# A change to a kernel

A Trainium2 kernel in raw Bass. Each change is traced through the code before it is run; then its result is given, and at the end why.

## The inputs

From the reference program:

~~~python
kernel_name = 'mk_gnn_resnorm_d1_gnn_r8_727a1e'
~~~

The reference program's inputs, by name, type and shape:

~~~text
x: float32 [12500, 128]
src: int32 [212500]
dst: int32 [212500]
edge_attr_16: float32 [212500, 16]
L0_gnn_ee_w1: float32 [16, 128]
L0_gnn_ee_b1: float32 [128]
L0_gnn_ee_g1: float32 [128]
L0_gnn_ee_bb1: float32 [128]
L0_gnn_ee_w2: float32 [128, 128]
L0_gnn_ee_b2: float32 [128]
L0_gnn_mlp_w1: float32 [128, 128]
L0_gnn_mlp_b1: float32 [128]
L0_gnn_mlp_g1: float32 [128]
L0_gnn_mlp_bb1: float32 [128]
L0_gnn_mlp_w2: float32 [128, 128]
L0_gnn_mlp_b2: float32 [128]
L0_gnn_mlp_g2: float32 [128]
L0_gnn_mlp_bb2: float32 [128]
~~~

## The kernel

This version passes the check below. Parts that the changes do not touch are left out, as marked.

~~~python
from contextlib import ExitStack
import numpy as np
import concourse.bass as bass
from concourse import mybir
F32, F32R, I32, BF16 = mybir.dt.float32, mybir.dt.float32r, mybir.dt.int32, mybir.dt.bfloat16
ALU = mybir.AluOpType
ACT = mybir.ActivationFunctionType
AX_X = mybir.AxisListType.X
P = 128
N, E, D, ED = 12500, 212500, 128, 16
EPS = 1e-5
GROUP_TILES = 8
GROUP_EDGES = GROUP_TILES * P
# ... lines 14 to 19 stand in the diff
SPLITS = 3
BLOCKS = 100
LIST = 20
LISTS = BLOCKS // LIST
LIST_COLS = LIST * NARROW
GATHER = (6, 5, 5, 5)
STREAMS = len(GATHER)
GATHER_AT = (0, 6, 11, 16, 21)
DENSE = 11
SETS = (DENSE + 1) // 2
MATCHES = ((0, 4), (4, 8), (8, DENSE))
PACKS_AT = (0, 4, 8, 11, 14, 17, LIST)
MIXED_TILES = GATHER_AT[-1] + DENSE
ROUNDS_ALL = -(-N // NARROW)
NT = -(-(N + WINDOW) // 32) * 32
NO_NODE = 1 << 20
PAIR = 2
PARTS = 4
BODY = 4
BODIES = GROUPS // BODY
# ... lines 40 to 48 left out
PER = 4
MIXED = TILES // MIXED_TILES
MIXED_BODIES = MIXED // 2
# ... lines 52 to 57 stand in the diff
BASES = DENSE_AT + MIXED * DENSE
RING = 3
GAP = 7712
STRIDE = NT + GAP
# ... lines 62 to 65 left out
def wait(engine, semaphore, value):
    if isinstance(value, int) and value <= 0:
        return
    engine.wait_ge(semaphore, value)
def build(nc, a):
    with ExitStack() as ctx:
        def sb(name, shape, dt=F32):
            return ctx.enter_context(nc.sbuf_tensor(name, shape, dt))
        def sem(name):
            return ctx.enter_context(nc.semaphore(name))
        table = sb("table", [P, 2, STRIDE])
        flat = table[:].rearrange("p k n -> p (k n)")
        taken = [NT, STRIDE + NT]
        def carve(k, cols, parts=P):
            taken[k] += cols
            assert taken[k] <= (k + 1) * STRIDE
            return flat[0:parts, taken[k] - cols:taken[k]]
# ... lines 83 to 87 left out
        column_sums = carve(0, 1)
        gram1 = carve(0, ED)
        gram = carve(0, P)
# ... lines 91 to 97 stand in the diff
        src_low = flat[:, NT:NT + DENSE * MIXED]
        assert NT + DENSE * MIXED <= SPLIT_AT
        h_split = flat[:, SPLIT_AT:SPLIT_AT + BLOCKS * SPLITS * D // 2].bitcast(BF16)
        rows = carve(1, 4 * GROUP_TILES * D).rearrange("p (s n) -> p s n", s=4)
# ... lines 102 to 107 stand in the diff
        near_rows = carve(1, GATHER_AT[-1] * D).rearrange("p (t d) -> p t d", d=D)
        low_match = carve(1, 2 * DENSE * P // 2).bitcast(BF16).rearrange("p (v t n) -> p v t n", v=2, t=DENSE)
        near_onehot = carve(1, 2 * GATHER[0] * NEAR).rearrange("p (s t w) -> p s t w", s=2, w=NEAR)
# ... lines 111 to 114 left out
        rel = sb("rel", [P, ALL_TILES])
# ... lines 116 to 120 left out
        ones_bf = sb("ones_bf", [P, P], BF16)
# ... lines 122 to 129 left out
        colvec = sb("colvec", [P, 7])
        mean_row = sb("mean_row", [1, ED])
        mean_col = sb("mean_col", [ED, 1])
# ... lines 133 to 146 stand in the diff
        counts = counts_even[:], counts_odd
        list_from = sb("list_from_sb", [P, LISTS])
        keys = sb("keys", [P, 2, LISTS, DENSE])
# ... lines 150 to 153 left out
        iota = summed[:, 0, 0:WINDOW]
        quarters = summed[:, 0, 0:D]
        key = summed[:].rearrange("p k n -> p (k n)")[:, D:D + DENSE * MIXED]
        ln = sb("ln", [P, 8 * PER * 3])
        center = sb("center_sb", [P, P])
        src_dense = spare[:, 2 * DENSE * MIXED:3 * DENSE * MIXED].bitcast(I32)
# ... lines 160 to 177 stand in the diff
        with nc.Block() as block:
            @block.sync
            def _(sp):
# ... lines 181 to 184 left out
                def reload(s, i):
                    sp.wait_ge(gram_done, i * GRAM_SLOTS + (s + 1 - GRAM_SLOTS))
# ... lines 187 to 189 left out
                sp.dma_start(table[0:MIXED, 1, 0:MIXED_EDGES].bitcast(I32), a["dst_mixed"]).then_inc(groups_in, 16)
                sp.dma_start(dst_i, a["dst_tiles"]).then_inc(dst_in, 16)
# ... lines 192 to 197 left out
            def _(act):
# ... lines 199 to 207 left out
                for k, n in enumerate(("ee_b2", "mlp_b1", "mlp_g1", "mlp_bb1", "mlp_b2", "mlp_g2", "mlp_bb2")):
                    act.dma_start(colvec[:, k:k + 1], a[n].rearrange("(d o) -> d o", o=1)).then_inc(weights_in, 16)
# ... lines 210 to 238 stand in the diff
                pool.memset(ones_bf[:], 1.0).then_inc(cleared, 1)
                pool.memset(table[:, 0, 0:NT], 0.0).then_inc(cleared, 1)
                pool.wait_ge(base_ready, 2)
                pool.memset(table[:, 1, 0:NT], 0.0).then_inc(cleared, 1)
            @block.tensor
            def _(pe):
                def gram_slot(n, s, i):
                    pe.wait_ge(gram_in[s], 16 * (i + 1))
                    for b in range(GRAM_BLOCKS):
                        mm = pe.matmul(ps[:, 0, 0:P + 1], gram_rows[:, s, b, 0:P], gram_rows[:, s, b, :],
                                       start=(n == 0 and b == 0), stop=True, skip_group_check=True)
                    mm.then_inc(gram_done, 1)
                pe.wait_ge(ones_set, 1)
                for s in range(GRAM_SLOTS):
                    gram_slot(s, s, 0)
                with pe.Fori(1, GRAM_BODIES) as i:
                    for s in range(GRAM_SLOTS):
# ... lines 256 to 263 stand in the diff
                pe.wait_ge(weights_in, 16 * WEIGHTS)
                pe.matmul(ps[0:1, 1, 0:ED], column_sums, fold[:], start=True, stop=True)
# ... lines 266 to 277 left out
                pe.matmul(ps[:, 0, 0:1], ee_shift[0:1, :], ones[0:1, 0:1], start=True, stop=True).then_inc(pe_step, 1)
            @block.vector
            def _(dve):
                steps = [0]
                def link(ins):
                    steps[0] += 1
                    ins.then_inc(step, 1)
# ... lines 285 to 316 stand in the diff
                dve.tensor_scalar(wide[:, 2:3], wide[:, 1:2], -1.0, 1.0, ALU.mult, ALU.add).then_inc(spread, 1)
# ... lines 318 to 336 stand in the diff
                link(dve.tensor_copy(column_sums, ps[:, 0, P:P + 1]))
                dve.wait_ge(pe_step, 1)
# ... lines 339 to 343 left out
                link(dve.tensor_tensor(cov[:], cov1[:], ps[0:ED, 5, 0:ED], ALU.subtract))
                dve.wait_ge(pe_step, 3)
# ... lines 346 to 352 stand in the diff
                link(dve.tensor_tensor(bnrow[:, 2, :], ps[:, 7, D:2 * D], rowvec[:, 0, :], ALU.add))
                link(dve.tensor_tensor(bnrow[:, 3, :], rowvec[:, 0, :], bnrow[:, 2, :], ALU.subtract))
# ... lines 355 to 360 left out
                link(dve.tensor_scalar(ee_w1high, ee_w1f, low_rows[:, 1:2], None, ALU.mult))
                dve.tensor_tensor(ee_w1parts[:], ee_w1f, ee_w1high.bitcast(F32), ALU.subtract)
# ... lines 363 to 371 stand in the diff
            sem(n) for n in ("matched", "listed", "list_kept", "packed", "splits_summed", "folded", "dense_added", "keyed",
# ... lines 373 to 379 stand in the diff
        def open_round(windows):
            with nc.Block() as block:
                @block.gpsimd
                def _(pool):
                    for s in round_sems:
                        pool.sem_clear(s)
                @block.vector
                def _(dve):
                    at = 0
                    for first, last, views, width in windows:
                        dve.tensor_scalar(base_i[:, at:at + last - first], base[0:1, first:last], float(width), float(N),
                                          ALU.add, ALU.min)
                        for view in views:
                            dve.tensor_scalar(view, view, -float(width), None, ALU.add)
# ... lines 394 to 439 stand in the diff
                    def load(i, s):
                        for part in range(PARTS):
                            sp.dma_start(ea[part * PAIR * ED:(part + 1) * PAIR * ED, s, :],
                                         a["edges_t"][:, bass.ds((i * 2 + s) * 2 * GROUP_COLS, 2 * GROUP_COLS)]
                                         ).then_inc(ea_in[s], 16)
                    load(0, 0)
                    load(0, 1)
                    with sp.Fori(1, BODIES) as i:
                        for s in range(2):
                            sp.wait_ge(parts_done, i * BODY + (2 * s - 2))
                            load(i, s)
                @block.scalar
                def _(act):
                    def high(i, u):
                        if u % 2 == 0:
                            act.wait_ge(ea_in[u // 2], 16 * PARTS * (i + 1))
# ... lines 456 to 466 stand in the diff
                        wait(pool, features_done, i * BODY + (u - 1))
                        pool.wait_ge(high_done, i * BODY + u + 1)
# ... lines 469 to 484 stand in the diff
                        body(i)
                    body(BODIES - 1, last=True)
                @block.tensor
                def _(pe):
                    def features(g, u):
                        wait(pe, clamped, g - 1)
                        pe.wait_ge(parts_done, g + 1)
                        for pair in range(GROUP_TILES // PAIR):
                            mm = pe.matmul(ps[:, 2 * (u % 2) + pair // 2, (pair % 2) * PAIR * D:(pair % 2 + 1) * PAIR * D],
                                           ea_parts[:, u % 2, pair * P:(pair + 1) * P], ee_w1parts[:],
# ... lines 495 to 525 stand in the diff
        dense_rel = in_units[:, :, GATHER_AT[-1]:]
        x_in, h_out = ([sem(f"{n}{s}") for s in range(4)] for n in ("x_in", "h_out"))
        nodes_in, wide_iota_in, bits = sem("nodes_in"), sem("wide_iota_in"), sem("bits")
        projected, h_half, h_ready, h_kept, turned, h_copied = (
            sem(n) for n in ("projected", "h_half", "h_ready", "h_kept", "turned", "h_copied"))
        high_kept, rest_ready, mid_kept, low_kept = (
            sem(n) for n in ("high_kept", "rest_ready", "mid_kept", "low_kept"))
# ... lines 533 to 539 left out
        def over_chunks(engine, step_of, slots=2):
# ... lines 541 to 569 left out
        with nc.Block() as block:
            @block.sync
            def _(sp):
                def load(c, s, n):
                    wait(sp, h_ready, c - 3)
                    sp.dma_start(stage_x[:, s % 4, 0:n], a["x_t"][:, bass.ds(c * CHUNK, n)]).then_inc(x_in[s % 4], 16)
# ... lines 576 to 578 left out
                sp.dma_start(wide_iota, a["iota"]).then_inc(wide_iota_in, 16)
# ... lines 580 to 583 left out
            def _(pe):
                def project(c, s, n):
                    wait(pe, h_half, c - 3)
                    pe.matmul(ps[:, s % 4, 0:n], ee_w2[:], table[:, 0, bass.ds(c * CHUNK, n)], start=True, stop=True
                              ).then_inc(projected, 1)
                def turn_h(c, s, n):
                    pe.wait_ge(h_ready, c + 1)
                    pe.wait_ge(edge_made, 2)
                    wait(pe, high_kept, c - 3)
                    wait(pe, rest_ready, c - 3)
                    turn(pe, 4 + s % 4, staged_h[:, s % 4, :], CHUNK).then_inc(turned, 1)
                pe.matmul(ps[:, 7, 0:1], ee_w2[:], shift_col[:], start=True, stop=True).then_inc(edge_made, 1)
                lagging(pe, [project, between, turn_h], slots=8)
            @block.vector
            def _(dve):
                def combine(c, s, n):
                    dve.wait_ge(projected, c + 1)
                    wait(dve, turned, c - 3)
                    wait(dve, h_kept, c - 3)
# ... lines 603 to 612 left out
                def rest(c, s, n):
                    dve.wait_ge(high_kept, c + 1)
                    wait(dve, low_kept, c - 3)
                    dve.tensor_tensor(in_blocks(rests[s % 4]), in_blocks(ps[:, 4 + s % 4, :]), splits_of(c, 0),
# ... lines 617 to 626 stand in the diff
                dense_base = base[:, DENSE_AT:].rearrange("p (s t) -> p s t", t=DENSE)
                for j in range(STREAMS):
# ... lines 629 to 646 left out
            def _(act):
                def keep(c, s, n):
                    act.wait_ge(h_ready, c + 1)
                    act.copy(table[:, 0, bass.ds(c * CHUNK, n)], staged_h[:, s % 4, 0:n]).then_inc(h_kept, 1)
                def copy_rows(c, s, n):
                    act.wait_ge(turned, c + 1)
                    wait(act, h_out[s % 4], uses(c, s % 4, 4))
                    act.copy(staged_rows[:, s % 4, :], ps[:, 4 + s % 4, :]).then_inc(h_copied, 1)
                    act.copy(splits_of(c, 0), in_blocks(ps[:, 4 + s % 4, :])).then_inc(high_kept, 1)
                lagging(act, [keep, between, copy_rows], slots=8)
        LIST_BANKS, PACK_BANKS = (1, 2, 3), (5, 7)
# ... lines 658 to 664 left out
        with nc.Fori(0, rounds):
            open_round([(GROUPS, SPAN_AT, gathered_rel, NEAR),
                        (SPAN_AT, DENSE_AT, [dense_rel], NARROW)])
            with nc.Block() as block:
# ... lines 669 to 681 left out
                def _(pool):
# ... lines 683 to 690 left out
                    def body(i):
                        for v in range(2):
                            pool.wait_ge(idx_in[v], 16 * (i + 1))
                            for u in range(STREAMS):
                                gather((i * 2 + v) * STREAMS + u, u, v)
# ... lines 696 to 699 left out
                def _(pe):
                    def list_set(s, v, c, k):
# ... lines 702 to 704 left out
                        for t in set_of(k):
                            mm = pe.matmul(ps[:, LIST_BANKS[p % RING], (t % 2) * LIST_COLS:(t % 2 + 1) * LIST_COLS],
                                           low_match[:, v, t, :], match[:, t, :], start=True, stop=True)
                        mm.then_inc(listed, 1)
                    def pack(s, v, c, k):
# ... lines 710 to 714 left out
                        for b in range(PACKS_AT[k], PACKS_AT[k + 1]):
                            j = c * LIST + b
                            mm = pe.matmul(ps[:, PACK_BANKS[v], 0:SPLITS * D], counts[(v * LISTS + c) % 2][:, b, :],
# ... lines 718 to 721 left out
                    def sums(s, u):
# ... lines 723 to 726 left out
                        for t in range(GATHER[u]):
                            mm = pe.matmul(ps[:, 4 + 2 * (u % 2), 0:NEAR], near_rows[:, GATHER_AT[u] + t, :],
# ... lines 729 to 734 left out
                    def body(i, first=False, last=False):
                        for v in range(2):
                            s = i * 2 + v
                            late = 1 if last and v else 0
                            for c in range(LISTS):
                                for k in range(SETS):
                                    list_set(s, v, c, k)
                                    if c:
                                        pack(s, v, c - 1, k)
                                    elif not (first and v == 0):
                                        pack(s - 1, 1 - v, LISTS - 1, k)
                                if late <= c < STREAMS:
                                    sums(s, c - late)
                                if c == 1 and not (first and v == 0):
                                    fold(s - 1, 1 - v)
# ... lines 750 to 758 left out
                def _(act):
# ... lines 760 to 769 left out
                    def body(i):
                        for v in range(2):
                            for c in range(LISTS):
                                for k in range(SETS):
                                    keep_set(i * 2 + v, v, c, k)
# ... lines 775 to 807 left out
                    def add_window(s, u, denses):
                        g = s * STREAMS + u
                        at = dve.value_load(base_i[0:1, bass.ds(g, 1)], min_val=0, max_val=N)
                        dve.wait_ge(sums_done, g + 1)
                        wait(dve, added, g)
                        wait(dve, dense_added, denses)
                        here = table[:, 0, bass.ds(at, NEAR)]
                        dve.tensor_tensor(here, here, ps[:, 4 + 2 * (u % 2), 0:NEAR], ALU.add).then_inc(added, 1)
# ... lines 816 to 852 left out
                    def body(i, first=False, last=False):
                        for v in range(2):
                            unit(i * 2 + v, v, first and v == 0, last and v == 1)
# ... lines 856 to 897 left out
        made, stats, ready, bn_root = ([sem(f"{n}{k}") for k in range(2)]
# ... lines 899 to 965 left out
        with nc.Block() as block:
# ... lines 967 to 989 left out
            def _(pe):
                def center_rows(c, s, n):
                    pe.wait_ge(residual, c + 1)
                    wait(pe, normed, c - (BANKS - 1))
                    for k in range(PER):
                        mm = pe.matmul(ps[0:n // PER, s, k * D:(k + 1) * D], summed[:, s % 2, k:n:PER], center[:],
# ... lines 996 to 1020 left out
            def _(act):
                def relu(c, s, n):
                    wait(act, residual, c - 3)
                    act.activation(staged_relu[:, s % 4, 0:n], y2[:, bass.ds(c * CHUNK, n)], ACT.Relu,
                                   bias=bn_col[:, 1, 3:4], scale=bn_col[:, 1, 1:2]).then_inc(relu2, 1)
                def square(c, s, n):
                    q = n // PER
                    act.wait_ge(centered, c + 1)
                    wait(act, measured, c - 3)
# ... lines 1030 to 1036 left out
def kernel(x, src, dst, edge_attr_16, L0_gnn_ee_w1, L0_gnn_ee_b1, L0_gnn_ee_g1, L0_gnn_ee_bb1, L0_gnn_ee_w2,
# ... lines 1038 to 1041 left out
    def laid(v):
        return np.ascontiguousarray(v)
    padded = TILES * P
    x, src, dst, edges = (np.asarray(v) for v in (x, src, dst, edge_attr_16))
    src_p = np.zeros(padded, src.dtype)
    src_p[:E] = src
    dst_p = np.full(padded, NO_NODE, dst.dtype)
# ... lines 1049 to 1055 stand in the diff
    w1bd = np.zeros((PARTS, PAIR, ED, PAIR, D), w1.dtype)
    for q in range(PAIR):
        w1bd[:, q, :, q] = w1
# ... lines 1059 to 1061 left out
    eye = np.eye(P, dtype=np.float32)
    arrays = {
        "x": laid(x), "x_t": laid(x.T),
# ... lines 1065 to 1071 stand in the diff
                        .reshape(PAIR * ED, TILES // PAIR * P)),
        "ee_w1bd": laid(w1bd.reshape(P, PAIR * D)), "low_rows": laid(low.reshape(P, 2)),
        "ee_w1": laid(w1), "ee_w2": laid(L0_gnn_ee_w2),
# ... lines 1075 to 1079 left out
        "ident": eye, "center": laid(eye - np.float32(1.0 / D)), "iota": laid(np.tile(np.arange(LIST_COLS, dtype=np.float32), (P, 1))),
        "block_mask": laid(np.kron(np.eye(P // ED, dtype=np.float32), np.ones((ED, ED), np.float32))),
        "fold": laid(np.tile(np.eye(ED, dtype=np.float32), (P // ED, 1))),
# ... lines 1083 to 1090 left out
~~~

## The check

Each version is built for the chip and then run in the instruction-level simulator with its race detector on. The run must end, and the outputs must be finite and agree with the reference within bounds. A version can fail by a data race, a semaphore race, a deadlock, NaN or inf, wrong values, a read of memory that it has not written, or a refusal by the build. The simulator fills memory that was never written with NaN and refuses most reads of bytes that still belong to an earlier tile. The race detector takes semaphore waits and drains, with what follows from them, as order. Queue order serves between TensorE's matmuls and transposes, except in the row-tile case below; on another engine it does not order a compute instruction's write after an earlier compute instruction's read, whatever the distance. It also counts as data races, when nothing orders them, two engines on one PSUM bank and 32-partition quadrant, reads included; two matmuls from different row tiles of one tiling mode into one bank and quadrant; and two Pool instructions in which different Q7 cores both read or both write the same 16 partitions, the cores being counted from each operand's start partition. A wait on an engine's compute instruction covers its earlier compute instructions. Most reads of SBUF or PSUM bytes last written under another tensor's name are refused, padding included.

## Change 1, to the kernel above

~~~diff
--- before.py
+++ after.py
@@ -14,6 +14,8 @@
 GROUPS = -(-E // GROUP_EDGES)
 TILES = GROUPS * GROUP_TILES
 WINDOW = 96
+SLIM = 16
+QUARTERS = 4
 NEAR = 64
 NARROW = 11
 SPAN = 104
@@ -52,6 +54,8 @@
 NEAR_GROUPS = STREAMS * MIXED
 MIXED_EDGES = MIXED_TILES * P
 ROW_GROUPS = MIXED_TILES // GROUP_TILES
+GROUP_SETS = GROUP_TILES // QUARTERS
+ROW_ENDS = MIXED_TILES + ROW_GROUPS + STREAMS + 1
 ALL_TILES = TILES
 SPAN_AT = GROUPS + NEAR_GROUPS
 DENSE_AT = SPAN_AT + MIXED
@@ -91,7 +95,9 @@
         rowvec = carve(0, 3 * D).rearrange("p (k d) -> p k d", k=3)
         bnrow = carve(0, 5 * D).rearrange("p (k d) -> p k d", k=5)
         block_mask = carve(0, P)
-        dst_i = carve(0, ALL_TILES).bitcast(I32)
+        tile_base = carve(0, ALL_TILES)
+        dst_i = tile_base.bitcast(I32)
+        group_place = carve(0, GROUPS * GROUP_SETS)
         ones = carve(0, P)
         ee_shift = carve(0, D)
         ee_w1 = carve(0, D, ED)
@@ -102,6 +108,12 @@
         onehot = carve(1, 2 * GROUP_TILES * WINDOW).rearrange("p (s t w) -> p s t w", s=2, w=WINDOW)
         stage_x = carve(1, 4 * CHUNK).rearrange("p (s n) -> p s n", s=4)
         spare = stage_x.rearrange("p s n -> p (s n)")
+        taken[1] = STRIDE + NT
+        edge_rows = carve(1, 2 * GROUP_TILES * (D + 1)).rearrange("p (s t w) -> p s t w", s=2, w=D + 1)
+        slim_onehot = carve(1, 2 * GROUP_TILES * SLIM).rearrange("p (s t w) -> p s t w", s=2, w=SLIM)
+        tile_sums = carve(1, 2 * GROUP_SETS * D).rearrange("p (s k d) -> p s k d", s=2, d=D)
+        tile_counts = carve(1, 2 * GROUP_SETS * P // 2).bitcast(BF16).rearrange("p (s k d) -> p s k d", s=2, d=P)
+        group_placing = carve(1, 2 * GROUP_SETS * WINDOW).rearrange("p (s k w) -> p s k w", s=2, w=WINDOW)
         taken[1] = STRIDE + NT
         gram_rows = carve(1, GRAM_SLOTS * GRAM_BLOCKS * (P + 1)).rearrange("p (s b w) -> p s b w", s=GRAM_SLOTS, w=P + 1)
         taken[1] = STRIDE + NT
@@ -133,14 +145,13 @@
         cov = sb("cov", [ED, ED])
         cov1 = sb("cov1", [ED, ED])
         prod = sb("prod", [ED, 2, D])
-        least = sb("least", [MIXED, ROW_GROUPS])
-        most = sb("most", [MIXED, ROW_GROUPS])
-        least_mixed = sb("least_mixed", [MIXED, STREAMS + DENSE + 1])
-        most_mixed = sb("most_mixed", [MIXED, STREAMS + DENSE + 1])
+        least = sb("least", [MIXED, ROW_ENDS])
+        most = sb("most", [MIXED, ROW_ENDS])
+        turned_ends = sb("turned_ends", [MIXED, QUARTERS, MIXED_TILES // QUARTERS])
         base = sb("base", [P, BASES])
         base_i = sb("base_i", [1, max(GROUPS, DENSE_AT - GROUPS)], I32)
         place = sb("place", [P, MIXED])
-        place_col = sb("place_col_sb", [P, 1])
+        place_col = sb("place_col_sb", [P, 2])
         wide = sb("wide", [P, 4])
         rounds_i = sb("rounds_i", [1, 1], I32)
         counts_even = sb("counts_even", [P, LIST, P], BF16)
@@ -160,18 +171,19 @@
         ln_squares, ln_root, ln_rstd = (ln[:, m * 8 * PER:(m + 1) * 8 * PER].rearrange("p (s k) -> p s k", s=8) for m in range(3))
         bits_of = [spare[:, k * DENSE * MIXED:(k + 1) * DENSE * MIXED].bitcast(I32) for k in range(2)]
         counts_flat = counts_even[:].rearrange("p b w -> p (b w)")
-        halves = counts_flat[:, 0:2 * (GROUP_TILES // 2) * WINDOW].rearrange("p (s t w) -> p s t w", s=2, w=WINDOW)
         rests = [summed[:, 0, :], summed[:, 1, :], counts_flat[:, 0:2 * CHUNK].bitcast(F32),
                  counts_flat[:, 2 * CHUNK:4 * CHUNK].bitcast(F32)]
         ps = ctx.enter_context(nc.psum_tensor("ps", [P, 8, 512], F32))
         base_dram = nc.dram_tensor("base_scratch", (BASES,), F32, kind="Internal").ap()
+        tiles_dram = nc.dram_tensor("tiles_scratch", (MIXED * MIXED_TILES,), F32, kind="Internal").ap()
+        quarters_dram = nc.dram_tensor("quarters_scratch", (QUARTERS, GROUPS * GROUP_SETS), F32, kind="Internal").ap()
         turned_dram = nc.dram_tensor("base_turned", (DENSE, MIXED), F32, kind="Internal").ap()
         h_dram = nc.dram_tensor("h_scratch", (N, D), F32, kind="Internal").ap()
         weights_in, dst_in, groups_in, base_out, base_in = (
             sem(n) for n in ("weights_in", "dst_in", "groups_in", "base_out", "base_in"))
         gram_in = [sem(f"gram_in{s}") for s in range(GRAM_SLOTS)]
-        gram_done, ones_set, wide_ready, edge_made, ends, place_in = (
-            sem(n) for n in ("gram_done", "ones_set", "wide_ready", "edge_made", "ends", "place_in"))
+        gram_done, ones_set, wide_ready, edge_made, ends, place_in, tile_in = (
+            sem(n) for n in ("gram_done", "ones_set", "wide_ready", "edge_made", "ends", "place_in", "tile_in"))
         base_ready, step, pe_step, cleared = sem("base_ready"), sem("step"), sem("pe_step"), sem("cleared")
         root_ready, spread = sem("root_ready"), sem("spread")
         WEIGHTS = 16 + 7
@@ -210,29 +222,43 @@
                 act.wait_ge(cleared, 1)
                 act.activation(act_warm[:], eps[:], ACT.Sqrt)
                 act.wait_ge(base_ready, 1)
-                act.dma_start(base_dram[0:GROUPS].rearrange("(r j) -> r j", j=ROW_GROUPS), least[:]).then_inc(base_out, 16)
-                act.dma_start(base_dram[GROUPS:SPAN_AT].rearrange("(r j) -> r j", j=STREAMS), least_mixed[:, 0:STREAMS]
+                at = MIXED_TILES
+                act.dma_start(base_dram[0:GROUPS].rearrange("(r j) -> r j", j=ROW_GROUPS), least[:, at:at + ROW_GROUPS]
                               ).then_inc(base_out, 16)
-                act.dma_start(base_dram[SPAN_AT:DENSE_AT].rearrange("(r o) -> r o", o=1), least_mixed[:, STREAMS + DENSE:]
+                at += ROW_GROUPS
+                act.dma_start(base_dram[GROUPS:SPAN_AT].rearrange("(r j) -> r j", j=STREAMS), least[:, at:at + STREAMS]
+                              ).then_inc(base_out, 16)
+                at += STREAMS
+                act.dma_start(base_dram[SPAN_AT:DENSE_AT].rearrange("(r o) -> r o", o=1), least[:, at:at + 1]
                               ).then_inc(base_out, 16)
                 act.dma_start(base_dram[DENSE_AT:BASES].rearrange("(r t) -> r t", t=DENSE),
-                              least_mixed[:, STREAMS:STREAMS + DENSE]).then_inc(base_out, 16)
+                              least[:, GATHER_AT[-1]:MIXED_TILES]).then_inc(base_out, 16)
+                act.dma_start(tiles_dram.rearrange("(r t) -> r t", t=MIXED_TILES), least[:, 0:MIXED_TILES]
+                              ).then_inc(base_out, 16)
+                act.dma_start(quarters_dram.rearrange("q (r i) -> r q i", r=MIXED), turned_ends[:]).then_inc(base_out, 16)
                 for t in range(DENSE):
                     act.dma_start(turned_dram[t, :].rearrange("(r o) -> r o", o=1),
-                                  least_mixed[:, STREAMS + t:STREAMS + t + 1]).then_inc(base_out, 16)
-                act.wait_ge(base_out, 16 * (4 + DENSE))
+                                  least[:, GATHER_AT[-1] + t:GATHER_AT[-1] + t + 1]).then_inc(base_out, 16)
+                act.wait_ge(base_out, 16 * (6 + DENSE))
                 act.dma_start(base[:], base_dram.rearrange("(o g) -> o g", o=1).broadcast_to([P, BASES])
                               ).then_inc(base_in, 16)
-                act.wait_ge(ones_set, 2)
+                act.wait_ge(ones_set, 3)
+                for q in range(QUARTERS):
+                    act.dma_start(group_place[32 * q:32 * q + SLIM, :],
+                                  quarters_dram[q:q + 1, :].broadcast_to([SLIM, GROUPS * GROUP_SETS])).then_inc(place_in, 16)
                 for t in range(DENSE):
                     act.dma_start(place[t * NARROW:(t + 1) * NARROW, :],
                                   turned_dram[t:t + 1, :].broadcast_to([NARROW, MIXED])).then_inc(place_in, 16)
+                act.wait_ge(spread, 1)
+                act.dma_start(tile_base, tiles_dram.rearrange("(o t) -> o t", o=1).broadcast_to([P, ALL_TILES])
+                              ).then_inc(tile_in, 16)
                 act.wait_ge(pe_step, 4)
                 act.activation(bnrow[:, 2, :], ps[:, 7, 0:D], ACT.Sqrt, bias=eps[:]).then_inc(root_ready, 1)
             @block.gpsimd
             def _(pool):
                 pool.memset(gram_rows[:, :, :, P:], 1.0).then_inc(ones_set, 1)
                 pool.memset(place[:], 0.0).then_inc(ones_set, 1)
+                pool.memset(group_place, 0.0).then_inc(ones_set, 1)
                 pool.memset(eps[:], EPS).then_inc(cleared, 1)
                 pool.memset(ones, 1.0).then_inc(cleared, 1)
                 pool.memset(wide[:], 0.0).then_inc(cleared, 1)
@@ -256,8 +282,7 @@
                         gram_slot(None, s, i)
                 pe.wait_ge(cleared, 2)
                 pe.wait_ge(spread, 3)
-                pe.matmul(ps[:, 6, 0:1], ones, wide[:, 0:1], start=True, stop=False)
-                pe.matmul(ps[:, 6, 0:1], ones, wide[:, 3:4], start=False, stop=True).then_inc(wide_ready, 1)
+                pe.matmul(ps[:, 6, 0:1], ones, wide[:, 0:1], start=True, stop=True).then_inc(wide_ready, 1)
                 for s in range(GRAM_REST):
                     gram_slot(None, s, GRAM_BODIES)
                 pe.wait_ge(step, 2)
@@ -285,32 +310,35 @@
                     dve.wait_ge(step, steps[0])
                 dve.wait_ge(groups_in, 16)
                 mixed = table[0:MIXED, 1, 0:MIXED_EDGES].bitcast(I32)
-                for k, (op, near, far) in enumerate(((ALU.min, least, least_mixed), (ALU.max, most, most_mixed))):
-                    dve.tensor_reduce(near[:], mixed.rearrange("r (j e) -> r j e", j=ROW_GROUPS), AX_X, op)
-                    for j in range(STREAMS):
-                        dve.tensor_reduce(far[:, j:j + 1], mixed[:, GATHER_AT[j] * P:GATHER_AT[j + 1] * P], AX_X, op)
-                    dve.tensor_reduce(far[:, STREAMS:STREAMS + DENSE],
-                                      mixed[:, GATHER_AT[-1] * P:].rearrange("r (t e) -> r t e", t=DENSE), AX_X, op
+                for k, (op, far) in enumerate(((ALU.min, least), (ALU.max, most))):
+                    dve.tensor_reduce(far[:, 0:MIXED_TILES], mixed.rearrange("r (t e) -> r t e", e=P), AX_X, op
                                       ).then_inc(ends, 1)
                     dve.wait_ge(ends, k + 1)
-                    dve.tensor_reduce(far[:, STREAMS + DENSE:], far[:, STREAMS:STREAMS + DENSE], AX_X, op
+                    at = MIXED_TILES
+                    dve.tensor_reduce(far[:, at:at + ROW_GROUPS],
+                                      far[:, 0:MIXED_TILES].rearrange("r (j t) -> r j t", j=ROW_GROUPS), AX_X, op)
+                    at += ROW_GROUPS
+                    for j in range(STREAMS):
+                        dve.tensor_reduce(far[:, at + j:at + j + 1], far[:, GATHER_AT[j]:GATHER_AT[j + 1]], AX_X, op)
+                    at += STREAMS
+                    if k == 0:
+                        dve.tensor_copy(turned_ends[:], far[:, 0:MIXED_TILES].rearrange("r (i q) -> r q i", q=QUARTERS))
+                    dve.tensor_reduce(far[:, at:at + 1], far[:, GATHER_AT[-1]:MIXED_TILES], AX_X, op
                                       ).then_inc(base_ready, 1)
                 dve.wait_ge(dst_in, 16)
                 dve.wait_ge(base_ready, 2)
                 dve.tensor_tensor(most[:], most[:], least[:], ALU.subtract)
-                dve.tensor_tensor(most_mixed[:], most_mixed[:], least_mixed[:], ALU.subtract)
                 dve.tensor_copy(rel[:], dst_i).then_inc(spread, 1)
                 dve.wait_ge(spread, 1)
-                dve.tensor_scalar(most[:], most[:], float(WINDOW), None, ALU.is_ge)
-                dve.tensor_scalar(most_mixed[:, 0:STREAMS], most_mixed[:, 0:STREAMS], float(NEAR), None, ALU.is_ge)
-                dve.tensor_scalar(most_mixed[:, STREAMS + DENSE:], most_mixed[:, STREAMS + DENSE:], float(SPAN), None,
-                                  ALU.is_ge)
-                dve.tensor_scalar(most_mixed[:, STREAMS:STREAMS + DENSE], most_mixed[:, STREAMS:STREAMS + DENSE],
-                                  float(NARROW), None, ALU.is_ge).then_inc(spread, 1)
+                at = 0
+                for last, width in ((GATHER_AT[-1], SLIM), (MIXED_TILES, NARROW), (MIXED_TILES + ROW_GROUPS, WINDOW),
+                                    (ROW_ENDS - 1, NEAR), (ROW_ENDS, SPAN)):
+                    ins = dve.tensor_scalar(most[:, at:last], most[:, at:last], float(width), None, ALU.is_ge)
+                    at = last
+                ins.then_inc(spread, 1)
                 dve.wait_ge(cleared, 3)
                 dve.wait_ge(spread, 2)
-                dve.tensor_reduce(wide[0:MIXED, 0:1], most[:], AX_X, ALU.max)
-                dve.tensor_reduce(wide[0:MIXED, 3:4], most_mixed[:], AX_X, ALU.max).then_inc(spread, 1)
+                dve.tensor_reduce(wide[0:MIXED, 0:1], most[:], AX_X, ALU.max).then_inc(spread, 1)
                 dve.wait_ge(wide_ready, 1)
                 dve.tensor_scalar(wide[:, 1:2], ps[:, 6, 0:1], 0.5, None, ALU.is_ge).then_inc(spread, 1)
                 dve.wait_ge(spread, 4)
@@ -318,19 +346,23 @@
                 dve.tensor_scalar(rounds_i[:], wide[0:1, 1:2], float(ROUNDS_ALL - 1), 1.0, ALU.mult, ALU.add)
                 dve.wait_ge(base_in, 16)
                 dve.wait_ge(spread, 5)
-                dve.wait_ge(place_in, 16 * DENSE)
+                dve.wait_ge(place_in, 16 * (DENSE + QUARTERS))
                 dve.wait_ge(weights_in, 16 * WEIGHTS)
+                by_group = group_place.rearrange("p (g k) -> p g k", k=GROUP_SETS)
+                dve.tensor_tensor(by_group, by_group, base[:, 0:GROUPS].unsqueeze(2).broadcast_to([P, GROUPS, GROUP_SETS]),
+                                  ALU.subtract)
                 dve.tensor_tensor(place[:], place[:], base[:, SPAN_AT:DENSE_AT], ALU.subtract).then_inc(spread, 1)
                 dve.wait_ge(spread, 6)
+                dve.tensor_scalar(group_place, group_place, wide[:, 2:3], place_col[:, 1:2], ALU.mult, ALU.add)
                 dve.tensor_scalar(place[:], place[:], wide[:, 2:3], place_col[:, 0:1], ALU.mult, ALU.add)
-                for first, last, width in ((SPAN_AT, BASES, NARROW), (GROUPS, SPAN_AT, NEAR), (0, GROUPS, WINDOW)):
-                    ins = dve.tensor_scalar(base[:, first:last], base[:, first:last], wide[:, 2:3], float(width),
-                                            ALU.mult, ALU.subtract)
-                ins.then_inc(spread, 1)
+                for first, last, width in ((SPAN_AT, BASES, NARROW), (GROUPS, SPAN_AT, NEAR), (0, GROUPS, SLIM)):
+                    dve.tensor_scalar(base[:, first:last], base[:, first:last], wide[:, 2:3], float(width),
+                                      ALU.mult, ALU.subtract)
+                dve.wait_ge(tile_in, 16)
+                dve.tensor_scalar(tile_base, tile_base, wide[:, 2:3], float(SLIM), ALU.mult, ALU.subtract
+                                  ).then_inc(spread, 1)
                 dve.wait_ge(spread, 7)
-                in_groups = rel[:, 0:TILES].rearrange("p (g t) -> p g t", t=GROUP_TILES)
-                dve.tensor_tensor(in_groups, in_groups,
-                                  base[:, 0:GROUPS].unsqueeze(2).broadcast_to([P, GROUPS, GROUP_TILES]), ALU.subtract)
+                dve.tensor_tensor(rel[:], rel[:], tile_base, ALU.subtract)
                 dve.wait_ge(gram_done, GRAM_LOADS)
                 dve.wait_ge(weights_in, 16 * WEIGHTS)
                 link(dve.tensor_tensor(gram, ps[:, 0, 0:P], block_mask, ALU.mult))
@@ -346,7 +378,6 @@
                 link(dve.tensor_tensor(prod[:, 0, :], ps[0:ED, 6, 0:D], ee_w1, ALU.mult))
                 link(dve.tensor_scalar(prod[:, 1, :], ee_w1, mean_col[:, 0:1], None, ALU.mult))
                 dve.wait_ge(pe_step, 4)
-                dve.tensor_copy(ps[:, 5, 0:WINDOW], iota)
                 dve.wait_ge(root_ready, 1)
                 link(dve.reciprocal(bnrow[:, 0, :], bnrow[:, 2, :]))
                 link(dve.tensor_tensor(bnrow[:, 1, :], bnrow[:, 0, :], rowvec[:, 1, :], ALU.mult))
@@ -363,9 +394,9 @@
                 dve.wait_ge(pe_step, 5)
                 link(dve.tensor_copy(shift_col[:], ps[:, 0, 0:1]))
         ea_in = [sem("ea_in0"), sem("ea_in1")]
-        high_done, parts_done, features_done, clamped, onehot_done, sums_done, added, halved = (
+        high_done, parts_done, features_done, clamped, onehot_done, sums_done, added, sums_kept, placed = (
             sem(n) for n in ("high_done", "parts_done", "features_done", "clamped", "onehot_done", "sums_done", "added",
-                             "halved"))
+                             "sums_kept", "placed"))
         idx_in = [sem("idx_in0"), sem("idx_in1")]
         src_in = sem("src_in")
         matched, listed, list_kept, packed, splits_summed, folded, dense_added, keyed, prepared, padded_counts = (
@@ -373,7 +404,7 @@
                              "prepared", "padded_counts"))
         gathering = sem("gathering")
         gathered = [sem(f"gathered{s}") for s in range(4)]
-        round_sems = [*ea_in, high_done, parts_done, features_done, clamped, onehot_done, sums_done, added, halved,
+        round_sems = [*ea_in, high_done, parts_done, features_done, clamped, onehot_done, sums_done, added, sums_kept, placed,
                       matched, listed, list_kept, packed, splits_summed, folded, dense_added, keyed, prepared,
                       padded_counts,
                       src_in, *idx_in, gathering, *gathered]
@@ -394,46 +425,60 @@
                         at += last - first
         def move_base(dve, first, last, width):
             dve.tensor_scalar(base[:, first:last], base[:, first:last], float(width), None, ALU.add)
+        def sums_bank(u):
+            return ps[:, 4 + 2 * (u % 2), 0:GROUP_SETS * (D + 1)].rearrange("p (k w) -> p k w", w=D + 1)
+        def folded_at(u):
+            return ps[:, 5 + 2 * (u % 2), 0:2 * WINDOW].rearrange("p (k w) -> p k w", k=2)
         def window_sums(dve):
-            nodes = ps[:, 5, 0:WINDOW]
+            nodes = iota[:, 0:SLIM]
             def make_onehot(g, u):
                 wait(dve, sums_done, g - 1)
-                dve.tensor_tensor(onehot[:, u % 2],
-                                  nodes.unsqueeze(1).broadcast_to([P, GROUP_TILES, WINDOW]),
+                dve.tensor_tensor(slim_onehot[:, u % 2],
+                                  nodes.unsqueeze(1).broadcast_to([P, GROUP_TILES, SLIM]),
                                   rel[:, bass.ds(g * GROUP_TILES, GROUP_TILES)].unsqueeze(2)
-                                  .broadcast_to([P, GROUP_TILES, WINDOW]), ALU.is_equal).then_inc(onehot_done, 1)
+                                  .broadcast_to([P, GROUP_TILES, SLIM]), ALU.is_equal).then_inc(onehot_done, 1)
             def clamp(g, u):
                 dve.wait_ge(features_done, g + 1)
                 wait(dve, sums_done, g - 1)
                 b = 2 * (u % 2)
-                dve.tensor_tensor(rows[:, u % 2, :].rearrange("p (t d) -> p t d", d=D),
+                dve.tensor_tensor(edge_rows[:, u % 2, :, 0:D],
                                   ps[:, b:b + 2, :].rearrange("p b (t d) -> p (b t) d", d=D),
                                   ee_negshift[:].unsqueeze(1).broadcast_to([P, GROUP_TILES, D]), ALU.max
                                   ).then_inc(clamped, 1)
             def add_window(g, u):
                 at = dve.value_load(base_i[0:1, bass.ds(g, 1)], min_val=0, max_val=NT - WINDOW)
-                dve.wait_ge(sums_done, g + 1)
+                dve.wait_ge(folded, g + 1)
                 wait(dve, added, g)
                 here = table[:, 0:2, bass.ds(at, WINDOW)]
-                made = ps[:, 4 + 2 * (u % 2), 0:2 * WINDOW].rearrange("p (k w) -> p k w", k=2)
-                dve.tensor_tensor(here, here, made, ALU.add
-                                  ).then_inc(added, 1)
-            def body(i, last=False):
+                dve.tensor_tensor(here, here, folded_at(u), ALU.add).then_inc(added, 1)
+            def place_groups(g, u):
+                wait(dve, folded, g - 1)
+                dve.tensor_tensor(group_placing[:, u % 2],
+                                  iota.unsqueeze(1).broadcast_to([P, GROUP_SETS, WINDOW]),
+                                  group_place[:, bass.ds(g * GROUP_SETS, GROUP_SETS)].unsqueeze(2)
+                                  .broadcast_to([P, GROUP_SETS, WINDOW]), ALU.is_equal).then_inc(placed, 1)
+            def body(i, first=False, last=False):
                 for u in range(BODY):
                     if not (last and u == BODY - 1):
                         make_onehot(i * BODY + u + 1, u + 1)
                         clamp(i * BODY + u + 1, u + 1)
-                    add_window(i * BODY + u, u)
+                    place_groups(i * BODY + u, u)
+                    if not (first and u == 0):
+                        add_window(i * BODY + u - 1, u - 1)
+            dve.memset(edge_rows[:, :, :, D:], 1.0)
+            for u in range(2):
+                dve.memset(sums_bank(u), 0.0)
             make_onehot(0, 0)
             clamp(0, 0)
-            body(0)
+            body(0, first=True)
             with dve.Fori(1, BODIES - 1) as i:
                 body(i)
             body(BODIES - 1, last=True)
+            add_window(GROUPS - 1, BODY - 1)
         nc.all_engine_barrier()
         rounds = nc.values_load(rounds_i[0:1, 0:1], min_val=1, max_val=ROUNDS_ALL)
         with nc.Fori(0, rounds):
-            open_round([(0, GROUPS, [rel[:, 0:TILES]], WINDOW)])
+            open_round([(0, GROUPS, [rel[:, 0:TILES]], SLIM)])
             with nc.Block() as block:
                 @block.sync
                 def _(sp):
@@ -456,11 +501,24 @@
                         wait(act, parts_done, i * BODY + (u - 1))
                         act.activation(ea_high[:, u % 2, :], ea[:, u // 2, (u % 2) * GROUP_COLS:(u % 2 + 1) * GROUP_COLS],
                                        ACT.Copy, scale=low_rows[:, 0:1]).then_inc(high_done, 1)
-                    for u in range(BODY):
-                        high(0, u)
-                    with act.Fori(1, BODIES) as i:
+                    def keep_sums(g, u):
+                        act.wait_ge(sums_done, g + 1)
+                        wait(act, folded, g - 1)
+                        act.copy(tile_counts[:, u % 2], sums_bank(u)[:, :, D:].broadcast_to([P, GROUP_SETS, P]))
+                        act.copy(tile_sums[:, u % 2], sums_bank(u)[:, :, 0:D]).then_inc(sums_kept, 1)
+                    def body(i, last=False):
                         for u in range(BODY):
-                            high(i, u)
+                            if u < 2:
+                                high(i, u + 2)
+                            elif not last:
+                                high(i + 1, u - 2)
+                            keep_sums(i * BODY + u, u)
+                    high(0, 0)
+                    high(0, 1)
+                    body(0)
+                    with act.Fori(1, BODIES - 1) as i:
+                        body(i)
+                    body(BODIES - 1, last=True)
                 @block.gpsimd
                 def _(pool):
                     def split(i, u):
@@ -469,16 +527,11 @@
                         pool.tensor_tensor(ea_parts[:, u % 2, :],
                                            ea[:, u // 2, (u % 2) * GROUP_COLS:(u % 2 + 1) * GROUP_COLS],
                                            ea_high[:, u % 2, :].bitcast(F32), ALU.subtract).then_inc(parts_done, 1)
-                    def halve(i, u):
-                        pool.wait_ge(onehot_done, i * BODY + u + 1)
-                        wait(pool, sums_done, i * BODY + (u - 1))
-                        pool.tensor_tensor(halves[:, u % 2], onehot[:, u % 2, 0:GROUP_TILES // 2],
-                                           onehot[:, u % 2, GROUP_TILES // 2:], ALU.add).then_inc(halved, 1)
                     def body(i, last=False):
                         for u in range(BODY):
                             if not (last and u == BODY - 1):
                                 split(i if u < BODY - 1 else i + 1, (u + 1) % BODY)
-                            halve(i, u)
+                    pool.tensor_scalar(tile_base, tile_base, float(SLIM), None, ALU.add)
                     split(0, 0)
                     body(0)
                     with pool.Fori(1, BODIES - 1) as i:
@@ -495,31 +548,43 @@
                                            start=True, stop=True)
                         mm.then_inc(features_done, 1)
                     def sums(g, u):
-                        wait(pe, added, g - 1)
+                        wait(pe, sums_kept, g - 1)
                         pe.wait_ge(onehot_done, g + 1)
-                        pe.wait_ge(halved, g + 1)
-                        for t in range(GROUP_TILES // 2):
-                            pe.matmul(ps[:, 4 + 2 * (u % 2), WINDOW:2 * WINDOW], ones_bf[:], halves[:, u % 2, t, :],
-                                      start=(t == 0), stop=(t == GROUP_TILES // 2 - 1))
                         pe.wait_ge(clamped, g + 1)
                         for t in range(GROUP_TILES):
-                            mm = pe.matmul(ps[:, 4 + 2 * (u % 2), 0:WINDOW], rows[:, u % 2, t * D:(t + 1) * D],
-                                           onehot[:, u % 2, t, :], start=(t == 0), stop=(t == GROUP_TILES - 1))
+                            q = t % QUARTERS
+                            mm = pe.matmul(sums_bank(u)[32 * q:32 * q + SLIM, t // QUARTERS, :], slim_onehot[:, u % 2, t, :],
+                                           edge_rows[:, u % 2, t, :], start=True, stop=True, tile_position=(0, 32 * q))
                         mm.then_inc(sums_done, 1)
-                    def body(i, last=False):
+                    def fold_tiles(g, u):
+                        wait(pe, added, g - 1)
+                        pe.wait_ge(sums_kept, g + 1)
+                        pe.wait_ge(placed, g + 1)
+                        for k in range(GROUP_SETS):
+                            pe.matmul(folded_at(u)[:, 1, :], tile_counts[:, u % 2, k, :],
+                                      group_placing[:, u % 2, k, :].bitcast(BF16)[:, 1:2 * WINDOW:2],
+                                      start=(k == 0), stop=(k == GROUP_SETS - 1))
+                        for k in range(GROUP_SETS):
+                            mm = pe.matmul(folded_at(u)[:, 0, :], tile_sums[:, u % 2, k, :], group_placing[:, u % 2, k, :],
+                                           start=(k == 0), stop=(k == GROUP_SETS - 1))
+                        mm.then_inc(folded, 1)
+                    def body(i, first=False, last=False):
                         for u in range(BODY):
                             g = i * BODY + u
                             if not (last and u == BODY - 1):
                                 features(g + 1, u + 1)
                             sums(g, u)
+                            if not (first and u == 0):
+                                fold_tiles(g - 1, u - 1)
                     features(0, 0)
-                    body(0)
+                    body(0, first=True)
                     with pe.Fori(1, BODIES - 1) as i:
                         body(i)
                     body(BODIES - 1, last=True)
+                    fold_tiles(GROUPS - 1, BODY - 1)
                 @block.vector
                 def _(dve):
-                    move_base(dve, 0, GROUPS, WINDOW)
+                    move_base(dve, 0, GROUPS, SLIM)
                     window_sums(dve)
         in_units = rel[:, 0:MIXED * MIXED_TILES].rearrange("p (s t) -> p s t", t=MIXED_TILES)
         gathered_rel = [in_units[:, :, GATHER_AT[j]:GATHER_AT[j + 1]] for j in range(STREAMS)]
@@ -617,10 +682,7 @@
                                       ALU.subtract).then_inc(rest_ready, 1)
                 dve.wait_ge(edge_made, 1)
                 dve.tensor_tensor(per_edge[:], ps[:, 7, 0:1], colvec[:, 0:1], ALU.add).then_inc(edge_made, 1)
-                in_groups = rel[:, 0:TILES].rearrange("p (g t) -> p g t", t=GROUP_TILES)
-                dve.tensor_tensor(in_groups, in_groups,
-                                  base[:, 0:GROUPS].unsqueeze(2).broadcast_to([P, GROUPS, GROUP_TILES]), ALU.add
-                                  ).then_inc(bits, 1)
+                dve.tensor_tensor(rel[:], rel[:], tile_base, ALU.add).then_inc(bits, 1)
                 dve.wait_ge(bits, 1)
                 dve.wait_ge(edge_made, 2)
                 near_base = base[:, GROUPS:SPAN_AT].rearrange("p (s j) -> p s j", j=STREAMS)
@@ -1049,7 +1111,9 @@
     dst_p[:E] = dst
     dst_near = np.pad(dst, (0, padded - E), mode="edge")
     src_units = src_p.reshape(MIXED, MIXED_TILES, P)
-    place_col = np.where(np.arange(P) < DENSE * NARROW, np.arange(P) % NARROW, -N).astype(np.float32)
+    rows_of_place = np.arange(P)
+    place_col = np.stack([np.where(rows_of_place < DENSE * NARROW, rows_of_place % NARROW, -N),
+                          np.where(rows_of_place % 32 < SLIM, rows_of_place % 32, -N)], axis=1).astype(np.float32)
     edges_p = np.zeros((padded, ED), edges.dtype)
     edges_p[:E] = edges
     w1 = np.asarray(L0_gnn_ee_w1)
@@ -1065,7 +1129,7 @@
         "src_tiles": laid(src_units[:, :GATHER_AT[-1]].reshape(-1, P).T),
         "src_dense": laid(src_units[:, GATHER_AT[-1]:].reshape(-1, P).T),
         "dst_tiles": laid(dst_p.reshape(TILES, P).T),
-        "dst_mixed": laid(dst_near.reshape(MIXED, MIXED_EDGES)), "place_col": laid(place_col.reshape(P, 1)),
+        "dst_mixed": laid(dst_near.reshape(MIXED, MIXED_EDGES)), "place_col": laid(place_col),
         "list_from": laid(np.tile(np.arange(LISTS, dtype=np.float32) * LIST_COLS, (P, 1))),
         "edges": laid(edges_p.reshape(P, TILES * ED)),
         "edges_t": laid(edges_p.reshape(TILES // PAIR, PAIR, P, ED).transpose(1, 3, 0, 2)
~~~

### Trace

**Step 1. Hunks.**
1. Constants `SLIM=16`, `QUARTERS=4`; derived `GROUP_SETS=2`, `ROW_ENDS=32+4+4+1=41`.
2. `tile_base` takes `dst_i`'s bytes (1664 columns); `group_place` adds 416 columns to half 0.
3. `edge_rows`, `slim_onehot`, `tile_sums`, `tile_counts`, `group_placing` are carved from `STRIDE + NT`.
4. `least`/`most` widened, `turned_ends` new, `place_col` gets two columns; `halves` goes.
5. `tiles_dram`, `quarters_dram`, `tile_in`; six DMAs plus 11 count on `base_out`.
6. Act loads `group_place` and `tile_base`; Pool clears `group_place`.
7. One `wide` matmul instead of two; DVE preamble rewritten.
8. The copy of `iota` into PSUM bank 5 is dropped.
9. `halved` gives way to `sums_kept` and `placed`; `folded` is used here too.
10. Window loop: column-tiled sums, Act evacuation, fold matmuls, delayed `add_window`.
11. The restore of `rel` uses `tile_base`; host `place_col` is stacked.

**Step 2. Sizes.** GROUPS = 208, TILES = 1664, MIXED = 52. Half 1's new views total 2064+256+512+256+384 = 3472 columns, inside the 4096 that `rows` takes from the point it is carved (nothing printed is carved there before it). `gram_rows` shares the bytes but belongs to the preamble, closed by `nc.all_engine_barrier()`. Half 0 prints 3761 columns of 7712; lines 83 to 87 are left out, so its total cannot be formed. Outside the table, growth is a few hundred bytes.

**Step 3. Tile ends.** `far[:, 0:32]` is reduced, counted on `ends`, and waited for before the second-level reductions. Slices: 32:36 groups, 36:40 streams, 40:41 span. Threshold ends are 21, 32, 36, 40, 41 with widths 16, 11, 96, 64, 104, matching those columns. `turned_ends` is written before the instruction that raises `base_ready`, and Act waits for 1, which covers it. `most` is thresholded after `spread` 1, reduced after 2.

**Step 4. Is the quarters layout right?** Tile t = 4i+q of row r goes to `turned_ends[r,q,i]`, then DRAM row q, column 8r+i. With g = 4r + t//8 and k = (t%8)//4, 8r+i = 2g+k. That is the column `bass.ds(g * GROUP_SETS, GROUP_SETS)` reads, and the sums use q = t%4, k = t//4. The layouts agree.

**Step 5. DMA and memset order.** Act waits 16*17 = 272 on `base_out` before any read of the scratch DRAM. `group_place` is loaded after `ones_set` 3, the Pool memset's own increment. `place_in` totals 16*15 = 240, the DVE wait. Can `tile_base` overwrite `dst_i` while DVE reads it? Act waits `spread` 1, which is the `rel` copy itself, and that copy had waited `dst_in`. No circle forms: that copy needs only `dst_in` and `base_ready` 2, and Act signals neither after its wait.

**Step 6. DVE preamble hazards.** `spread` runs 1 copy, 2 thresholds, 3 max, 4 and 5 `wide`, 6 `place`, 7 `tile_base`. The subtraction on `by_group` precedes the sixth increment, so the scaling of `group_place`, and of `base` that it read, follows a covering wait. `rel -= tile_base` follows 7. `wide` column 0 is zeroed on the other rows, so the single matmul sums defined values.

**Step 7. Values through a round.** Narrow case: `tile_base` = min-16, `rel` = dst-min+16, and `open_round` subtracts 16, giving dst-min. Pool adds 16 to `tile_base`, so the later `rel + tile_base` returns dst. In the wide case each round steps `rel`, `base` and `tile_base` by 16 alike, with ROUNDS_ALL = 1137, ample. Used rows of `group_place` hold tile min minus group min plus row; other rows have -12500 and never match 0..95.

**Step 8. Sums matmuls.** Output `[32q:32q+16, k, 129]` with column tile 32q matches its start partition. All use row tile 0. Each has `start=True`; k=0 and k=1 share a bank and quadrant in disjoint columns and nothing accumulates, and the Trainium skill's PSUM page says the flag clears bits, not data. 258 columns fit one bank. Are partitions 16 to 31 of each quadrant defined when Act reads all 128? `dve.memset(sums_bank(u), 0.0)` writes them before `make_onehot(0, 0)`, and PE waits for that `onehot_done`.

**Step 9. Fold.** Counts at most 128 are exact in bf16. The odd bf16 halves of fp32 1.0 are 0x3F80, so `[:, 1:2 * WINDOW:2]` gives 96 ones or zeros. The counts group closes before the sums group starts in the same bank; clearing bits there leaves finished data alone. Columns 0:96 get sums by feature and 96:192 counts on every partition, as `table[:, 0:2, ...]` needs.

**Step 10. Slots and banks.** Sums use banks 4 and 6, folds 5 and 7, features 0 to 3. `sums(g)` waits `sums_kept` g-1, so Act has finished g-2 in that bank. `keep_sums(g)` waits `folded` g-1 before reusing its SBUF slot. `fold_tiles(g)` waits `added` g-1. `place_groups(g)` waits `folded` g-1; `make_onehot` and `clamp` wait `sums_done` g-1. At u=0 the index u-1 = -1 gives parity 1 and bank 7, matching odd g-1. The last trip ends with fold 207 and add 207.

**Step 11. Can the queues lock?** PE: f0; f1 s0; f2 s1 F0; f3 s2 F1. DVE: clamp0; clamp1 place0; clamp2 place1 add0. clamp2 needs f2, which needs clamped 1 and parts 3; F0 needs keep0 and place0; add0 follows. Act runs high g+2 before keep g. high g+2 needs parts g+1, thus split g, which needs features g-1 and high g only. s(g) sits behind f(g+1), needing split g+1, whose high was issued before keep g. In the middle, keep 2 follows high 4, whose load waits only parts 2. On the last body no high is issued for u 2 and 3. It advances throughout. Removing `halve` removes its only waiter in PE too.

**Step 12. `iota` from SBUF.** It now stays live in `summed[:, 0, 0:96]` through the rounds. `key` starts at column 128, and `rests` is written in the later block. No printed write falls between.

**Step 13. `tile_base` in the h phase.** Are its bytes overwritten by `h_split` before the restore reads them? `SPLIT_AT` is left out. Act writes splits after `turned`, which needs `h_ready` from DVE. The restore is printed beside `per_edge`, and DVE waits `edge_made` 2 after it. Where the chunk loop is issued lies in lines 629 to 646; if it follows, as that wait suggests, the restore is covered by `h_ready`. Pool's update of `tile_base` precedes its `parts_done` increments, so it is ordered through PE and DVE.

**Step 14. Weighing.** No printed line yields a fault. The riskiest access is Act's full-partition read of `sums_bank`, closed by the per-round memset and `onehot_done`; the residual doubts are the half-0 space and the overlap of `h_split` with `tile_base`. The forecast is a pass.

Verdict before the run: it passes the check (chance of passing: 77 in 100).

### Result

The version passed the check. It also gave the right result on a Trainium2 chip.

## Why change 1 passed

A near version failed with a data race:

~~~text
PsumBankConflict: PSUM bank conflict (core 0): DVE READ(ps) and the earlier PE WRITE(ps) both use PSUM bank 4, partitions 0-31, and nothing orders them: the earlier instruction is PE instruction #259 and engine DVE is only synchronized with PE instructions through #250.
Prior Instruction I-790 :  PE Matmult out=[dt.float32@ps_set+2177:[[4096, 16], [1, 129]]] in=[dt.float32@table_set+33444:[[40640, 128], [1, 129]], dt.float32@table_set+35056:[[40640, 128], [1, 16]]] start_tensor_calc=True stop_tensor_calc=True tile_size=(128, 32) tile_position=(0, 0) 
[cut]
~~~

From that version to this one:

~~~diff
--- before.py
+++ after.py
@@ -379,5 +379,4 @@
                 link(dve.tensor_scalar(prod[:, 1, :], ee_w1, mean_col[:, 0:1], None, ALU.mult))
                 dve.wait_ge(pe_step, 4)
-                dve.tensor_copy(ps[:, 5, 0:WINDOW], iota)
                 dve.wait_ge(root_ready, 1)
                 link(dve.reciprocal(bnrow[:, 0, :], bnrow[:, 2, :]))
@@ -430,7 +429,7 @@
             return ps[:, 4 + 2 * (u % 2), 0:GROUP_SETS * (D + 1)].rearrange("p (k w) -> p k w", w=D + 1)
         def folded_at(u):
-            return ps[:, 4 + 2 * (u % 2), 320:320 + 2 * WINDOW].rearrange("p (k w) -> p k w", k=2)
+            return ps[:, 5 + 2 * (u % 2), 0:2 * WINDOW].rearrange("p (k w) -> p k w", k=2)
         def window_sums(dve):
-            nodes = ps[:, 5, 0:SLIM]
+            nodes = iota[:, 0:SLIM]
             def make_onehot(g, u):
                 wait(dve, sums_done, g - 1)
@@ -456,5 +455,5 @@
                 wait(dve, folded, g - 1)
                 dve.tensor_tensor(group_placing[:, u % 2],
-                                  ps[:, 5, 0:WINDOW].unsqueeze(1).broadcast_to([P, GROUP_SETS, WINDOW]),
+                                  iota.unsqueeze(1).broadcast_to([P, GROUP_SETS, WINDOW]),
                                   group_place[:, bass.ds(g * GROUP_SETS, GROUP_SETS)].unsqueeze(2)
                                   .broadcast_to([P, GROUP_SETS, WINDOW]), ALU.is_equal).then_inc(placed, 1)
~~~

The easiest place to break is DVE's `add_window(g)`, which reads the folded result while PE already writes `sums(g + 2)`. The old `sums` held PE back with `wait(pe, added, g - 1)`. The new one has `wait(pe, sums_kept, g - 1)`, which follows Act's evacuation and not DVE's add, so nothing orders that pair.

It is safe because `folded_at` returns `ps[:, 5 + 2 * (u % 2), ...]`, while sums stay in banks 4 and 6. In banks 5 and 7 `add_window` waits for `folded`, and `fold_tiles` waits for `added` g-1 before reusing the bank. The copy of `iota` into bank 5 had to go, and `nodes = iota[:, 0:SLIM]` reads SBUF.

The near version put the fold at column 320 of the sums' own bank. Its message names PE's write at 2177, which is 4*512 + 129: bank 4, k=1, a 16-partition tile at `tile_position=(0, 0)`, so t=4 of an even group. The DVE read is `add_window`'s, since no other printed DVE instruction of the window loop reads bank 4. If PE #250 ends F0, then the four feature matmuls of group 3 and the first five sums matmuls of group 2 reach #259.

The columns are disjoint. The rule is the Trainium skill's PSUM page, and the check's: two engines on one bank and quadrant must be ordered, whatever the address.

The trace in hindsight. Step 10 decided it: "Sums use banks 4 and 6, folds 5 and 7", with `fold_tiles(g)` waiting `added` g-1. It did not state that `sums` had lost its wait on `added`, and step 14 ranked Act's read of `sums_bank` as the riskiest access instead.

Step 7 is false in "other rows have -12500": in the narrow case those rows hold 0 minus the group's base, plus -12500, so -12500 minus the group minimum. They still match nothing in 0 to 95. Its "Used rows of `group_place` hold tile min minus group min plus row" holds in the narrow case only: in the wide case `wide[:, 2:3]` is 0 and those rows hold just their row number, 0 to 15.

Steps 2, 12 and 13 rested partly on left-out lines: half 0's total, later writes to `summed`, `SPLIT_AT` and the chunk loop's place. The build and check settle the space and, for this run, the overlap and order of `tile_base`.

To carry over. When an evacuation by another engine replaces the wait that guarded a PSUM bank, list every engine still reading that bank and check that a wait orders each against the next matmul there, or that its data lies in another bank; disjoint columns do not help.
